# Line-statistics schedule in the mixer's vector loop, router logits placed in other PSUM banks, and an earlier first z load in the experts stage

A Trainium2 kernel in raw Bass, reviewed for correctness before it was run.

## The reference

~~~python
import numpy as np
import jax
import jax.numpy as jnp
def _softmax(x, axis=-1):
    return jax.nn.softmax(x, axis=axis)
def _gelu(x):
    return jax.nn.gelu(x, approximate=True)
def _silu(x):
    return jax.nn.silu(x)
def _sigmoid(x):
    return jax.nn.sigmoid(x)
def _layernorm(x, axis=-1, eps=1e-5):
    m = jnp.mean(x, axis=axis, keepdims=True)
    v = jnp.var(x, axis=axis, keepdims=True)
    return (x - m) / jnp.sqrt(v + eps)
def _scatter_add(tgt, idx, src, axis=0):
    return tgt.at[idx].add(src)
def _segment_sum(src, seg, n):
    return jax.ops.segment_sum(src, seg, n)
kernel_name = 'mk_metaformer_d1_conv_nchw128_debcff'
def setup_inputs(seed: int = 0):
    np.random.seed(seed)
    _w = jnp.asarray
    def _rec_inputs():
        import jax
        import jax.numpy as jnp
        _gk = jax.random.key(seed)
        x = 1.648e-05 + 1 * jax.random.normal(jax.random.fold_in(_gk, 1), (8, 128, 96, 96), jnp.float32)
        return x
    x = _rec_inputs()
    def _L0_conv_setup():
        import jax, jax.numpy as jnp
        import numpy as np
        B, DIM, H, W = (8, 128, 96, 96)
        EPS = 1e-05
        def _mixer(x, W_in, b_in, dw_w, dw_b, gamma, beta, W_out, b_out):
            d = x.shape[-1]
            uv = x @ W_in.T + b_in
            u, v = jnp.split(uv, 2, axis=-1)
            u = jax.nn.silu(u)
            v = jnp.swapaxes(v, 1, 2)
            v = jax.lax.conv_general_dilated(v, dw_w, window_strides=(1,), padding=[(3, 3)], dimension_numbers=('NCH', 'OIH', 'NCH'), feature_group_count=d) + dw_b[None, :, None]
            v = jax.nn.silu(jnp.swapaxes(v, 1, 2))
            y = u * v
            mu = jnp.mean(y, axis=-1, keepdims=True)
            var = jnp.mean((y - mu) ** 2, axis=-1, keepdims=True)
            y = (y - mu) * jax.lax.rsqrt(var + EPS) * gamma + beta
            return y @ W_out.T + b_out
        key = jax.random.key(seed)
        ks = jax.random.split(key, 4)
        d = DIM
        return {'x': jax.random.normal(ks[0], (B, d, H, W), jnp.float32), 'W_in': jax.random.normal(ks[1], (2 * d, d), jnp.float32) * d ** (-0.5), 'b_in': jnp.zeros((2 * d,), jnp.float32), 'dw_w': jax.random.normal(ks[2], (d, 1, 7), jnp.float32) * 0.3, 'dw_b': jnp.zeros((d,), jnp.float32), 'gamma': jnp.ones((d,), jnp.float32), 'beta': jnp.zeros((d,), jnp.float32), 'W_out': jax.random.normal(ks[3], (d, d), jnp.float32) * d ** (-0.5), 'b_out': jnp.zeros((d,), jnp.float32)}
    _L0_conv_all = _L0_conv_setup()
    _L0_conv_in = {k: v for k, v in _L0_conv_all.items() if k in ('W_in', 'b_in', 'dw_w', 'dw_b', 'gamma', 'beta', 'W_out', 'b_out', )}
    del _L0_conv_all
    def _L0_ffn_setup():
        import jax, jax.numpy as jnp
        import numpy as np
        B, N, D, C, E, K = (8, 8192, 128, 128, 8, 2)
        key = jax.random.key(seed)
        k0, k1, k2 = jax.random.split(key, 3)
        x = jax.random.normal(k0, (B, N, D), dtype=jnp.float32)
        router_w = jax.random.normal(k1, (D, E), dtype=jnp.float32) * 0.05
        router_b = jnp.zeros((E,), dtype=jnp.float32)
        expert_w = jax.random.normal(k2, (E, D, C), dtype=jnp.float32) * (1.0 / np.sqrt(D))
        expert_b = jnp.zeros((E, C), dtype=jnp.float32)
        return {'x': x, 'router_w': router_w, 'router_b': router_b, 'expert_w': expert_w, 'expert_b': expert_b}
    _L0_ffn_all = _L0_ffn_setup()
    _L0_ffn_in = {k: v for k, v in _L0_ffn_all.items() if k in ('router_w', 'router_b', 'expert_w', 'expert_b', )}
    del _L0_ffn_all
    return {
        "x": x,
        "L0_conv_W_in": _L0_conv_in["W_in"],
        "L0_conv_b_in": _L0_conv_in["b_in"],
        "L0_conv_dw_w": _L0_conv_in["dw_w"],
        "L0_conv_dw_b": _L0_conv_in["dw_b"],
        "L0_conv_gamma": _L0_conv_in["gamma"],
        "L0_conv_beta": _L0_conv_in["beta"],
        "L0_conv_W_out": _L0_conv_in["W_out"],
        "L0_conv_b_out": _L0_conv_in["b_out"],
        "L0_ffn_router_w": _L0_ffn_in["router_w"],
        "L0_ffn_router_b": _L0_ffn_in["router_b"],
        "L0_ffn_expert_w": _L0_ffn_in["expert_w"],
        "L0_ffn_expert_b": _L0_ffn_in["expert_b"],
    }
def reference(x, L0_conv_W_in, L0_conv_b_in, L0_conv_dw_w, L0_conv_dw_b, L0_conv_gamma, L0_conv_beta, L0_conv_W_out, L0_conv_b_out, L0_ffn_router_w, L0_ffn_router_b, L0_ffn_expert_w, L0_ffn_expert_b):
    import jax
    import jax.numpy as jnp
    def _L0_conv_ref(x, W_in, b_in, dw_w, dw_b, gamma, beta, W_out, b_out):
        import jax, jax.numpy as jnp
        import numpy as np
        B, DIM, H, W = (8, 128, 96, 96)
        EPS = 1e-05
        def _mixer(x, W_in, b_in, dw_w, dw_b, gamma, beta, W_out, b_out):
            d = x.shape[-1]
            uv = x @ W_in.T + b_in
            u, v = jnp.split(uv, 2, axis=-1)
            u = jax.nn.silu(u)
            v = jnp.swapaxes(v, 1, 2)
            v = jax.lax.conv_general_dilated(v, dw_w, window_strides=(1,), padding=[(3, 3)], dimension_numbers=('NCH', 'OIH', 'NCH'), feature_group_count=d) + dw_b[None, :, None]
            v = jax.nn.silu(jnp.swapaxes(v, 1, 2))
            y = u * v
            mu = jnp.mean(y, axis=-1, keepdims=True)
            var = jnp.mean((y - mu) ** 2, axis=-1, keepdims=True)
            y = (y - mu) * jax.lax.rsqrt(var + EPS) * gamma + beta
            return y @ W_out.T + b_out
        Bc, C, Hh, Ww = x.shape
        L = Hh * Ww
        s_lr = jnp.transpose(x, (0, 2, 3, 1)).reshape(Bc, L, C)
        s_tb = jnp.transpose(x, (0, 3, 2, 1)).reshape(Bc, L, C)
        seqs = jnp.concatenate([s_lr, s_tb, s_lr[:, ::-1], s_tb[:, ::-1]], axis=0)
        y = _mixer(seqs, W_in, b_in, dw_w, dw_b, gamma, beta, W_out, b_out)
        y_lr, y_tb, y_rl, y_bt = jnp.split(y, 4, axis=0)
        y_rl = y_rl[:, ::-1]
        y_bt = y_bt[:, ::-1]
        m_lr = jnp.transpose(y_lr.reshape(Bc, Hh, Ww, C), (0, 3, 1, 2))
        m_rl = jnp.transpose(y_rl.reshape(Bc, Hh, Ww, C), (0, 3, 1, 2))
        m_tb = jnp.transpose(y_tb.reshape(Bc, Ww, Hh, C), (0, 3, 2, 1))
        m_bt = jnp.transpose(y_bt.reshape(Bc, Ww, Hh, C), (0, 3, 2, 1))
        return (m_lr + m_tb + m_rl + m_bt) * 0.25
    def _L0_ffn_ref(x, router_w, router_b, expert_w, expert_b):
        import jax, jax.numpy as jnp
        import numpy as np
        B, N, D, C, E, K = (8, 8192, 128, 128, 8, 2)
        router_probs = jax.nn.softmax(x @ router_w + router_b, axis=-1)
        top_p, top_i = jax.lax.top_k(router_probs, K)
        top_p = top_p / jnp.sum(top_p, axis=-1, keepdims=True)
        expert_out = jnp.einsum('bnd,edc->bnec', x, expert_w) + expert_b
        gathered = jnp.take_along_axis(expert_out, top_i[..., None], axis=2)
        return jnp.einsum('bnk,bnkc->bnc', top_p, gathered)
    def _gn(v, G=32, eps=1e-5):
        B_, C_, H_, W_ = v.shape
        g = v.reshape(B_, G, C_ // G, H_, W_)
        m = jnp.mean(g, axis=(2, 3, 4), keepdims=True)
        s = jnp.var(g, axis=(2, 3, 4), keepdims=True)
        return ((g - m) / jnp.sqrt(s + eps)).reshape(v.shape)
    def _ln_c(v, eps=1e-6):
        m = jnp.mean(v, axis=1, keepdims=True)
        s = jnp.var(v, axis=1, keepdims=True)
        return (v - m) / jnp.sqrt(s + eps)
    def _ln_t(v, eps=1e-5):
        m = jnp.mean(v, axis=-1, keepdims=True)
        s = jnp.var(v, axis=-1, keepdims=True)
        return (v - m) / jnp.sqrt(s + eps)
    def _to_tokens(v):
        B_, C_, H_, W_ = v.shape
        return v.reshape(B_, C_, H_ * W_).transpose(0, 2, 1)
    def _from_tokens(t, like):
        B_, C_, H_, W_ = like.shape
        return t.transpose(0, 2, 1).reshape(B_, C_, H_, W_)
    x = x + _L0_conv_ref(_ln_c(x), L0_conv_W_in, L0_conv_b_in, L0_conv_dw_w, L0_conv_dw_b, L0_conv_gamma, L0_conv_beta, L0_conv_W_out, L0_conv_b_out)
    t = _to_tokens(x)
    t = t + _L0_ffn_ref(_ln_t(t), L0_ffn_router_w, L0_ffn_router_b, L0_ffn_expert_w, L0_ffn_expert_b)
    x = _from_tokens(t, x)
    return x
_drawn_inputs = setup_inputs
def setup_inputs(seed=0):
    import zlib
    import numpy as np
    out = dict(_drawn_inputs(seed))
    spreads = {'L0_conv_b_in': (0.0, 0.1),
     'L0_conv_dw_b': (0.0, 0.1),
     'L0_conv_gamma': (1.0, 0.2),
     'L0_conv_beta': (0.0, 0.1),
     'L0_conv_b_out': (0.0, 0.1),
     'L0_ffn_router_b': (0.0, 0.1),
     'L0_ffn_expert_b': (0.0, 0.1)}
    factors = {}
    for name, (base, spread) in spreads.items():
        noise = np.random.default_rng([zlib.crc32(name.encode()), seed]).standard_normal(out[name].shape)
        drawn = base * np.exp(spread * noise) if base else spread * noise
        out[name] = jnp.asarray(drawn.astype(out[name].dtype))
    for name, factor in factors.items():
        out[name] = (out[name] * factor).astype(out[name].dtype)
    return out
~~~

## The kernel before

This version passed the check below.

Parts that the change does not touch are left out, as marked.

~~~python
import concourse.bass as bass
from concourse import mybir
from contextlib import ExitStack
F32 = mybir.dt.float32
BF16 = mybir.dt.bfloat16
F16 = mybir.dt.float16
ALU = mybir.AluOpType
ACT = mybir.ActivationFunctionType
AX = mybir.AxisListType
B, C, H, W = 8, 128, 96, 96
N = H * W
TAPS = 7
HALO = TAPS // 2
LINE = 96
WIN = LINE + 2 * HALO
KV = WIN + 1
GL = LINE // 2
NG = 4
CH = 4
NCHK = GL // CH
OCT = 8
NOCT = C // OCT
LC = 4
NLC = GL // LC
LN1 = 3 * W
NLN1 = N // LN1
RSTD_ROWS = 3 * 32
START = 1
EPS_LNC, EPS_MIX, EPS_TOK = 1e-6, 1e-5, 1e-5
H_SCALE = 16.0
W_TOP = 16.0
T_TOP = 1024.0
BV_TOP = 64.0
ONE = 4096.0
ONE_F16 = 0x6C00
Z_SCALE = 64.0
TINY = 1e-18
E = 8
TB = 4 * W
NTB = N // TB
TT = N // 128
TPC = TB // 128
def build(nc, x, w_in, b_in, dw_w, dw_b, gamma, beta, w_out, b_out, router_w, router_b, expert_w, expert_b, out):
    x_v = x.rearrange("b c h w -> b c (h w)")
    out_v = out.rearrange("b c h w -> b c (h w)")
    z_rows = nc.dram_tensor("z_rows", [B, C, N], F32).ap()
    z_cols = nc.dram_tensor("z_cols", [B, C, N], F32).ap()
    top = ExitStack()
    with top:
        def keep(name, shape, dt=F32):
            return top.enter_context(nc.sbuf_tensor(name, shape, dt))
# ... lines 52 to 60 left out
        psum = [top.enter_context(nc.psum_tensor(f"bank{i}", [128, 512], F32)) for i in range(4)]
        pairs = [top.enter_context(nc.psum_tensor(f"pair{i}", [128, 2, 512], F32)) for i in range(2)]
        mixer(nc, locals())
        experts(nc, locals())
def rstd_rows(nc, dve, i, vr, vparts, var, eps, s_ln, s_inv, s_sqrt, s_root):
    step = [0]
    def link(ins):
        step[0] += 1
        ins.then_inc(s_ln, 1)
        dve.wait_ge(s_ln, i * LN_CHAIN + step[0])
    link(nc.vector.tensor_scalar(vr[:, 0, :], var, eps, None, ALU.add))
# ... lines 72 to 83 left out
LN_CHAIN = 9
def mixer(nc, g):
# ... lines 86 to 90 left out
    with ctx:
        def sb(name, shape, dt=F32):
            return ctx.enter_context(nc.sbuf_tensor(name, shape, dt))
        def sem(name):
            return ctx.enter_context(nc.semaphore(name))
        TL, HL = LINE * 2 * C, (H + 2 * HALO) * W
# ... lines 97 to 105 left out
        OVER = -(-(N - C * GL) // GL)
# ... lines 107 to 130 left out
        with wctx:
            def ws(name, shape, dt=F32):
                return wctx.enter_context(nc.sbuf_tensor(name, shape, dt))
# ... lines 134 to 156 left out
            SLOTS = 4
# ... lines 158 to 161 left out
            with nc.Block() as block:
                @block.sync
                def _(sp):
# ... lines 165 to 173 left out
                    for k in range(3):
                        for j in range(CH):
                            sp.dma_start(bu3[k:k + 1, j, :], bu_part[:, k, :]).then_inc(s_load, 16)
                    sp.wait_ge(s_load, 16 * (10 + 3 * CH))
                @block.gpsimd
                def _(pool):
                    step = [0]
                    def done(ins):
                        step[0] += 1
                        ins.then_inc(s_pc, 1)
                        pool.wait_ge(s_pc, step[0])
                    done(nc.gpsimd.memset(ident[:, :], 0.0))
# ... lines 186 to 211 left out
                def _(dve):
                    step = [0]
                    def done(ins):
                        step[0] += 1
                        ins.then_inc(s_dv, 1)
                        dve.wait_ge(s_dv, step[0])
                    dve.wait_ge(s_load, 16 * 10)
# ... lines 219 to 311 left out
                def _(pe):
# ... lines 313 to 333 left out
                    pe.wait_ge(s_dv, DVE_OUT)
                    nc.tensor.matmul(pair[0][:, 1, 0:2], ones_f, srow[:, 6:8], start=True, stop=True).then_inc(s_pe, 1)
                    pe.wait_ge(s_dv, DVE_SETUP)
                    for m in range(LINE):
                        if m >= SLOTS:
                            pe.wait_ge(s_ready if m % 2 else s_ac, (m - SLOTS) // 2 + 1)
                        nc.tensor.matmul(slot(m), zband[:, LINE - 1 - m:LINE - 1 - m + KV], tap_hl, start=True, stop=False)
                        nc.tensor.matmul(slot(m), last, cb_hl, start=False, stop=True).then_inc(s_pe, 1)
        XL = 8
# ... lines 343 to 376 left out
        UV = NG * NCHK
        CV = NG * NOCT
        with nc.Block() as block:
# ... lines 380 to 396 left out
            def _(pe):
                with pe.Fori(0, B) as i:
# ... lines 399 to 464 left out
                    def conv(q):
                        o8 = (q % NOCT) * OCT
                        if q % NOCT == 0:
                            pe.wait_ge(s_vl, START + i * UV + (q // NOCT + 1) * NCHK)
                            pe.wait_ge(s_zt, START + i * UV + q // NOCT * NCHK)
                        if q % NOCT >= 2:
                            pe.wait_ge(s_sv, i * CV + q - 1)
# ... lines 472 to 481 left out
                    def turn(k):
                        grp, ch = divmod(k, NCHK)
                        pe.wait_ge(s_z, i * NG * NLC + grp * NLC + ch * CH // LC + 1)
                        if ch >= 2:
                            pe.wait_ge(s_zt, START + i * UV + k - 1)
# ... lines 487 to 505 left out
            def _(act):
                with act.Fori(0, B) as i:
# ... lines 508 to 537 left out
                    for grp in range(NG):
# ... lines 539 to 543 left out
                        def scale_reversed(c):
                            act.wait_ge(s_r, i * NG * NLC + grp * NLC + c + 1)
                            for l in range(LC):
                                y = buf_b[0:LINE, :, c * LC + l]
# ... lines 548 to 550 left out
                        for k in range(grp * NCHK, (grp + 1) * NCHK):
# ... lines 552 to 554 left out
                            act.wait_ge(s_zst[k % 2], START + i * (16 * (UV // 2)) + 16 * (k // 2))
                            nc.scalar.activation(zt[:, k % 2, :], pair[k % 2][:, 0, 0:CH * LINE], ACT.Copy).then_inc(s_zt, 1)
                            if grp < NG - 1:
                                uv_out(k + NCHK)
# ... lines 559 to 564 left out
            def _(pool):
                for s in from_one:
                    pool.sem_inc(s, START)
                with pool.Fori(0, B) as i:
# ... lines 569 to 579 left out
                    for grp in range(NG):
                        for q in range(grp * NOCT, (grp + 1) * NOCT):
                            o8 = (q % NOCT) * OCT
                            pool.wait_ge(s_sv, i * CV + q + 1)
                            nc.gpsimd.tensor_tensor(y_f[0:LINE, o8:o8 + OCT, :].rearrange("p c g -> p (c g)"),
                                                    buf_b[0:LINE, o8:o8 + OCT, :].rearrange("p c g -> p (c g)"),
                                                    sv[0:LINE, q % 2, 0, :], ALU.mult).then_inc(s_yf, 1)
                        for c in range(NLC):
                            pool.wait_ge(s_mv, i * NG * NLC + grp * NLC + c + 1)
                            nc.gpsimd.tensor_tensor(rstd[0:LINE, c % 2, :, :], st[0:LINE, 5 + c % 2, :, :],
                                                    mhalf[0:LINE, 0:1].unsqueeze(2).to_broadcast([LINE, LC, 2]), ALU.pow
                                                    ).then_inc(s_r, 1)
                            pool.wait_ge(s_r, i * NG * NLC + grp * NLC + c + 1)
                            y = y_f[0:LINE, :, c * LC:(c + 1) * LC]
                            nc.gpsimd.tensor_tensor(y, y, rstd[0:LINE, c % 2, :, 0].unsqueeze(1).to_broadcast([LINE, C, LC]),
                                                    ALU.mult).then_inc(s_sc, 1)
            @block.vector
            def _(dve):
                with dve.Fori(0, B) as i:
                    CHAIN = NG * NLC * CHAIN_PER_CHUNK
                    chain = [0]
                    def signal(ins):
                        chain[0] += 1
                        ins.then_inc(s_ch, 1)
                    def settled():
                        dve.wait_ge(s_ch, i * CHAIN + chain[0])
                    def centre(n):
                        dve.wait_ge(s_mean, i * NLN1 + n + 1)
                        v = xc[:, n * LN1:(n + 1) * LN1]
                        nc.vector.tensor_tensor(v, v, vbank[n % 2][:, 0:LN1], ALU.subtract).then_inc(s_xc, 1)
                    def normal(n):
                        dve.wait_ge(s_bc, i * NLN1 + n + 1)
                        dve.wait_ge(s_hl, START + i * NLN1 + max(n - 1, 0))
                        nc.vector.tensor_tensor(hf[:, n % 2, :], xc[:, n * LN1:(n + 1) * LN1], vbank[n % 2][:, 0:LN1],
# ... lines 614 to 621 left out
                    nc.vector.memset(y_f[96:128, 0:OVER, :].rearrange("p c g -> p (c g)").bitcast(mybir.dt.uint32), ONE_F16
                                     ).then_inc(s_one, 1)
                    def v_low(k):
                        grp, ch = divmod(k, NCHK)
                        ls = slice(ch * CH, (ch + 1) * CH)
                        dve.wait_ge(s_vh, i * UV + k + 1)
                        nc.vector.tensor_tensor(buf_a[0:WIN, :, ls, 1].rearrange("p c g -> p g c"),
                                                vbank[k % 2][0:WIN, :].rearrange("p (g c) -> p g c", g=CH),
                                                buf_a[0:WIN, :, ls, 0].rearrange("p c g -> p g c"), ALU.subtract
                                                ).then_inc(s_vl, 1)
                    def line_stats(grp, c, between):
                        for l in range(LC):
                            for d, y in enumerate((y_f, buf_b)):
                                ins = nc.vector.bn_stats(stats[0:LINE, l, d, :], y[0:LINE, :, c * LC + l])
                        signal(ins)
                        between[0]()
                        settled()
                        s = [stats[0:LINE, :, :, n] for n in range(6)]
                        nc.vector.tensor_tensor(st[0:LINE, 0, :, :], s[1], s[4], ALU.subtract)
                        signal(nc.vector.tensor_tensor(st[0:LINE, 1, :, :], s[2], s[5], ALU.add))
                        between[1]()
                        settled()
                        signal(nc.vector.tensor_tensor(st[0:LINE, 2, :, :], st[0:LINE, 0, :, :], st[0:LINE, 0, :, :], ALU.mult))
                        settled()
                        signal(nc.vector.scalar_tensor_tensor(out=st[0:LINE, 3, :, :], in0=st[0:LINE, 2, :, :],
                                                              scalar=C / 4.0, in1=st[0:LINE, 1, :, :],
                                                              op0=ALU.mult, op1=ALU.add))
                        settled()
                        nc.vector.tensor_scalar(st[0:LINE, 5 + c % 2, :, :], st[0:LINE, 3, :, :],
                                                1.0 / (C * Z_SCALE ** 2), EPS_MIX / Z_SCALE ** 2,
                                                ALU.mult, ALU.add).then_inc(s_mv, 1)
                    def lines_out(grp, c):
                        dve.wait_ge(s_sc, i * NG * NLC + grp * NLC + c + 1)
                        dve.wait_ge(s_sb, i * NG * NLC + grp * NLC + c + 1)
                        y = y_f[0:LINE, :, c * LC:(c + 1) * LC]
                        last = nc.vector.tensor_tensor(y, y, buf_b[0:LINE, :, c * LC:(c + 1) * LC], ALU.add)
                        last.then_inc(s_z, 1)
                    for k in range(NCHK):
                        v_low(k)
                    for grp in range(NG):
                        for q in range(grp * NOCT, (grp + 1) * NOCT):
                            o8 = (q % NOCT) * OCT
                            dve.wait_ge(s_yf, i * CV + q + 1)
                            b = buf_b[0:LINE, o8:o8 + OCT, :].rearrange("p c g -> p (c g)")
                            nc.vector.tensor_tensor(b, b, sv[0:LINE, q % 2, 1, :], ALU.mult).then_inc(s_yr, 1)
                        dve.wait_ge(s_yr, START + i * CV + (grp + 1) * NOCT)
                        assert LC == CH
                        for c in range(NLC + 3):
                            def sum_lines():
                                if 2 <= c <= NLC + 1:
                                    lines_out(grp, c - 2)
                            def next_low():
                                if c >= 3 and grp < NG - 1:
                                    v_low((grp + 1) * NCHK + c - 3)
                            if c < NLC:
                                line_stats(grp, c, (next_low, sum_lines))
                            else:
                                sum_lines()
                                next_low()
                    assert chain[0] == CHAIN
CHAIN_PER_CHUNK = 4
V_SCALE = H_SCALE * W_TOP
DVE_NATURAL = 5 + TAPS + 2 + 5
DVE_EVAC = DVE_NATURAL + 20
DVE_GAMMA = DVE_EVAC + 3
BU_PARTS = DVE_GAMMA + 6
DVE_CENTRED = BU_PARTS + 6 + 8 + 4
DVE_OUT = DVE_CENTRED + 5
DVE_SETUP = DVE_OUT + 4
POOL_CONSTS = 19
def experts(nc, g):
    x_v, z_rows, z_cols, out_v = g["x_v"], g["z_rows"], g["z_cols"], g["out_v"]
    ident, mean_w, mhalf, var_sel, row_sel = g["ident"], g["mean_w"], g["mhalf"], g["var_sel"], g["row_sel"]
    wout_hi, wout_lo, proj_b, scales = g["wout_hi"], g["wout_lo"], g["proj_b"], g["scales"]
    bank, pair = g["psum"], g["pairs"]
    ctx = ExitStack()
    with ctx:
        def sb(name, shape, dt=F32):
            return ctx.enter_context(nc.sbuf_tensor(name, shape, dt))
        def sem(name):
            return ctx.enter_context(nc.semaphore(name))
# ... lines 703 to 727 left out
        srow = sb("factor_row", [1, 6])
        esc = sb("expert_factors", [128, 6])
        lg = sb("lg", [128, TT, E])
        oh = sb("oh", [128, TT, E])
        l2 = sb("l2", [128, TT, E])
        gate = sb("gate", [128, TT, E])
        m1 = sb("m1", [128, TT])
        m2 = sb("m2", [128, TT])
        acc = sb("acc", [128, 2, C])
        part = sb("part", [128, 2, 4, C])
        fin = sb("fin", [128, 2, C])
        res = sb("res", [128, 2, TB])
        s_load = sem("expert_weights_loaded")
        s_pc = sem("expert_pool_constants")
        s_dv = sem("expert_dve_step")
        s_pe = sem("expert_pe_step")
        ew = x1[:, 0:E * C].rearrange("p (e c) -> p e c", e=E)
        neg = x1[:, 7 * E * C:8 * E * C]
        pb_row = x1[0:1, 8 * E * C:8 * E * C + C]
        pb_res = x1[0:1, 8 * E * C + C:8 * E * C + 2 * C]
        pb_part = x1[0:1, 8 * E * C + 2 * C:8 * E * C + 4 * C].bitcast(BF16)[:, 0:3 * C].rearrange("p (k n) -> p k n", k=3)
        eb_row = x1[0:1, 2 * E * C:3 * E * C]
        eb_res = x1[0:1, 3 * E * C:4 * E * C]
        eb_part = x1[0:1, 4 * E * C:6 * E * C].bitcast(BF16)[:, 0:3 * E * C].rearrange("p (k n) -> p k n", k=3)
        with nc.Block() as block:
            @block.sync
            def _(sp):
                sp.dma_start(ew, g["expert_w"].rearrange("e d c -> d e c")).then_inc(s_load, 16)
                sp.dma_start(rw[:, :], g["router_w"]).then_inc(s_load, 16)
                sp.dma_start(rb_row[:, :], g["router_b"].rearrange("(a e) -> a e", a=1)).then_inc(s_load, 16)
                sp.dma_start(eb_row, g["expert_b"].rearrange("(a e) c -> a (e c)", a=1)).then_inc(s_load, 16)
                sp.wait_ge(s_dv, BIAS_PARTS)
                for k in range(3):
                    sp.dma_start(eb3[k:k + 1, :], eb_part[:, k, :]).then_inc(s_load, 16)
                    sp.dma_start(pb3[k:k + 1, :], pb_part[:, k, :]).then_inc(s_load, 16)
                sp.wait_ge(s_load, 16 * 10)
            @block.gpsimd
            def _(pool):
                nc.gpsimd.memset(ones3[:, :], 1.0).then_inc(s_pc, 1)
                nc.gpsimd.memset(ones_row[:, :], 1.0).then_inc(s_pc, 1)
                for e in range(E):
# ... lines 769 to 771 left out
            def _(pe):
                pe.wait_ge(s_load, 16 * 4)
                pe.wait_ge(s_pc, 2 + E)
                nc.tensor.matmul(bank[0][:, 0:E], ones_row[:, :], rb_row[:, :], start=True, stop=True)
                pe.wait_ge(s_dv, EX_NATURAL)
                nc.tensor.matmul(bank[2][0:1, 0:C], proj_b[:, :], ident[:, :], start=True, stop=True)
                for n in range(4):
                    mm = nc.tensor.matmul(bank[1][0:1, n * C:(n + 1) * C], mxs[:, n:n + 1], ident[:, :], start=True, stop=True)
                mm.then_inc(s_pe, 1)
                pe.wait_ge(s_dv, EX_FACTORS)
                nc.tensor.matmul(bank[3][:, 0:6], ones_row[:, :], srow[:, :], start=True, stop=True).then_inc(s_pe, 1)
            @block.vector
            def _(dve):
                step = [0]
                def done(ins):
                    step[0] += 1
                    ins.then_inc(s_dv, 1)
                    dve.wait_ge(s_dv, step[0])
                dve.wait_ge(s_load, 16 * 4)
# ... lines 791 to 802 left out
                for n in range(2):
                    done(nc.vector.tensor_scalar(srow[:, 3 * n:3 * n + 1], q[:, 2 + n:3 + n], T_TOP, None, ALU.mult))
                    done(nc.vector.tensor_scalar(srow[:, 3 * n + 1:3 * n + 2], q[:, 2 + n:3 + n], T_TOP * H_SCALE, None, ALU.mult))
                    done(nc.vector.tensor_scalar(srow[:, 3 * n + 2:3 * n + 3], q[:, n:n + 1], 1.0 / (T_TOP * H_SCALE), None,
                                                 ALU.mult))
                assert step[0] == EX_FACTORS
                dve.wait_ge(s_pe, 2)
                done(nc.vector.tensor_copy(esc[:, :], bank[3][:, 0:6]))
                done(nc.vector.tensor_scalar(eb_row, eb_row, esc[0:1, 1:2], None, ALU.mult))
                done(nc.vector.tensor_scalar(pb_row, bank[2][0:1, 0:C], scales[0:1, 6:7], Z_SCALE, ALU.mult, ALU.mult))
                for row, rest, parts in ((eb_row, eb_res, eb_part), (pb_row, pb_res, pb_part)):
                    done(nc.vector.tensor_copy(parts[:, 0, :], row))
# ... lines 815 to 817 left out
                    done(nc.vector.tensor_copy(parts[:, 2, :], row))
                assert step[0] == BIAS_PARTS
                done(nc.vector.tensor_scalar(x1[:, 0:E * C], x1[:, 0:E * C], esc[:, 0:1], None, ALU.mult))
                done(nc.vector.tensor_copy(ew_hi[:, :, :], ew))
                done(nc.vector.tensor_tensor(ew_lo[:, :, :], ew, ew_hi[:, :, :], ALU.subtract))
                done(nc.vector.tensor_scalar(rw[:, :], rw[:, :], esc[:, 3:4], None, ALU.mult))
                done(nc.vector.tensor_copy(rw_hi[:, :], rw[:, :]))
                done(nc.vector.tensor_tensor(rw_lo[:, :], rw[:, :], rw_hi[:, :], ALU.subtract))
                done(nc.vector.tensor_copy(rb[:, :], bank[0][:, 0:E]))
        s_zr = sem("z_rows_loaded")
        s_zc = sem("z_cols_loaded")
        XL = 8
        s_x = [sem(f"residual_x_loaded_{p}") for p in range(XL)]
        s_za = sem("z_summed")
        s_zh = sem("z_high_done")
        s_zl = sem("z_low_done")
        s_pj = sem("projected")
        s_x1 = sem("x1_done")
        s_mean = sem("token_mean_done")
        s_xc = sem("token_centred")
# ... lines 838 to 850 left out
        s_ex = sem("gate_exponent_done")
        s_gate = sem("gates_done")
        s_ea = sem("experts_0_3_done")
        s_eb = sem("experts_4_7_done")
# ... lines 855 to 862 left out
        TPB = TT // 2
        from_one = (s_x1, s_res, s_xc, s_pj, s_var, s_hf, s_tl, s_fin, s_tr, s_st[0], s_st[1])
        with nc.Block() as block:
            @block.sync
            def _(sp):
                def load_x(i, p):
                    sp.dma_start(x1[:, p * (N // XL):(p + 1) * (N // XL)],
                                 x_v[bass.ds(i, 1), :, p * (N // XL):(p + 1) * (N // XL)].rearrange("b c n -> (b c) n")
                                 ).then_inc(s_x[p], 16)
                def load_z(i):
                    sp.dma_start(zr[:, :], z_rows[bass.ds(i, 1), :, :].rearrange("b c n -> (b c) n")).then_inc(s_zr, 16)
                    sp.dma_start(zc[:, :, :].rearrange("p w h -> p (w h)"),
                                 z_cols[bass.ds(i, 1), :, :].rearrange("b c n -> (b c) n")).then_inc(s_zc, 16)
                def store(i, n):
                    sp.dma_start(out_v[bass.ds(i, 1), :, n * TB:(n + 1) * TB].rearrange("b c n -> (b c) n"),
                                 res[:, n % 2, :]).then_inc(s_st[n % 2], 16)
                load_z(0)
                for p in range(XL):
                    load_x(0, p)
                with sp.Fori(1, B) as i:
                    sp.wait_ge(s_hf, START + i * NTB)
                    load_z(i)
                    for n in range(NTB):
                        sp.wait_ge(s_res, START + i * NTB - NTB + n + 1)
                        store(i - 1, n)
                        if (n + 1) % (NTB // XL) == 0:
                            load_x(i, n // (NTB // XL))
                for n in range(NTB):
                    sp.wait_ge(s_res, START + (B - 1) * NTB + n + 1)
                    store(B - 1, n)
                for p in range(2):
# ... lines 894 to 897 left out
            def _(pe):
                with pe.Fori(0, B) as i:
# ... lines 900 to 908 left out
                    def mean(n):
                        pe.wait_ge(s_x1, START + i * NTB + n + 1)
                        pe.wait_ge(s_xc, START + i * NTB + n)
                        nc.tensor.matmul(bank[2][:, 0:TB], mean_w[:, :], x1[:, tb(n)], start=True, stop=True).then_inc(s_mean, 1)
                    def var(n):
                        pe.wait_ge(s_sq, i * NTB + n + 1)
                        nc.tensor.matmul(bank[3][0:RSTD_ROWS, 0:TB], var_sel[:, 31 - n:31 - n + RSTD_ROWS], sq[:, n % 2, :],
                                         start=(n == 0), stop=(n == NTB - 1)).then_inc(s_var, 1)
                    def spread(n):
                        if n >= 2:
                            pe.wait_ge(s_hf, START + i * NTB + n - 1)
                        else:
                            pe.wait_ge(s_root, i + 1)
                        nc.tensor.matmul(bank[n % 2][:, 0:TB], row_sel[:, n:n + 1].to_broadcast([RSTD_ROWS, 128]), vparts,
                                         start=True, stop=True).then_inc(s_bc, 1)
                    for n in range(NTB + 2):
                        if n < NTB:
                            project(n)
                        if 1 <= n <= NTB:
                            mean(n - 1)
                        if n >= 2:
                            var(n - 2)
                    for n in range(NTB):
                        spread(n)
                    pe.wait_ge(s_tl, START + (i + 1) * NTB)
                    for t in range(TT):
                        ts = slice(t * 128, (t + 1) * 128)
                        o = pair[0][:, t // TPB, (t % TPB) * E:(t % TPB + 1) * E]
                        for k, (a, b) in enumerate(((tok_hi, rw_hi), (tok_hi, rw_lo), (tok_lo, rw_hi))):
                            mm = nc.tensor.matmul(o, a[:, ts], b[:, :], start=(t % TPB == 0 and k == 0), stop=(k == 2),
                                                  skip_group_check=True)
                    mm.then_inc(s_rt, 1)
                    def expert(t):
                        ts = slice(t * 128, (t + 1) * 128)
                        for half, (free, done) in enumerate(((s_acc, s_ea), (s_part, s_eb))):
                            if t >= 2:
                                pe.wait_ge(free, i * TT + t - 1)
                            o = pair[half][:, t % 2, :]
                            es = slice(half * 4, half * 4 + 4)
                            nc.tensor.matmul(o, ones3[:, 0:128], eb3[:, half * 4 * C:(half + 1) * 4 * C], start=True, stop=False)
                            for k, (a, b) in enumerate(((tok_hi, ew_hi), (tok_hi, ew_lo), (tok_lo, ew_hi))):
                                mm = nc.tensor.matmul(o, a[:, ts], b[:, es, :].rearrange("p e c -> p (e c)"),
                                                      start=False, stop=(k == 2))
                            mm.then_inc(done, 1)
                    def turn(t):
                        pe.wait_ge(s_fin, START + i * TT + t + 1)
                        n = t // TPC
                        if t % TPC == 0:
                            if n >= 2:
                                pe.wait_ge(s_res, START + i * NTB + n - 1)
                        mm = nc.tensor.transpose(bank[n % 2][:, (t % TPC) * 128:(t % TPC + 1) * 128], fin[:, t % 2, :],
                                                 ident[:, :])
                        mm.then_inc(s_tr, 1)
                    pe.wait_ge(s_gate, i + 1)
                    for t in range(TT + 2):
                        if t < TT:
                            expert(t)
                        if t >= 2:
                            turn(t - 2)
            @block.scalar
            def _(act):
                with act.Fori(0, B) as i:
                    def z_high(n):
                        act.wait_ge(s_za, i * NTB + n + 1)
                        act.wait_ge(s_pj, START + i * NTB + max(n - 1, 0))
                        nc.scalar.activation(z_hi[:, n % 2, :], zr[:, tb(n)], ACT.Copy).then_inc(s_zh, 1)
                    def square(n):
                        act.wait_ge(s_xc, START + i * NTB + n + 1)
                        act.wait_ge(s_var, START + i * NTB + max(n - 1, 0))
                        nc.scalar.activation(sq[:, n % 2, :], zr[:, tb(n)], ACT.Square).then_inc(s_sq, 1)
                    def high(n):
                        act.wait_ge(s_hf, START + i * NTB + n + 1)
# ... lines 981 to 991 left out
                    nc.scalar.activation(gate[:, :, :], lg[:, :, :], ACT.Exp).then_inc(s_ex, 1)
                    act.wait_ge(s_gate, i + 1)
                    for t in range(TT):
                        act.wait_ge(s_eb, i * TT + t + 1)
# ... lines 996 to 1001 left out
            def _(pool):
                for s in from_one:
                    pool.sem_inc(s, START)
                with pool.Fori(0, B) as i:
# ... lines 1006 to 1017 left out
                    for t in range(TT):
                        pool.wait_ge(s_part, i * TT + t + 1)
                        p = part[:, t % 2, :, :]
                        nc.gpsimd.tensor_tensor(p[:, 0:2, :], p[:, 0:2, :], p[:, 2:4, :], ALU.add).then_inc(s_pl, 1)
                        pool.wait_ge(s_pl, i * (2 * TT) + 2 * t + 1)
                        nc.gpsimd.tensor_tensor(p[:, 0, :], p[:, 0, :], p[:, 1, :], ALU.add).then_inc(s_pl, 1)
                        pool.wait_ge(s_pl, i * (2 * TT) + 2 * t + 2)
                        pool.wait_ge(s_acc, i * TT + t + 1)
                        pool.wait_ge(s_tr, START + i * TT + max(t - 1, 0))
                        nc.gpsimd.tensor_tensor(fin[:, t % 2, :], p[:, 0, :], acc[:, t % 2, :], ALU.add).then_inc(s_fin, 1)
            @block.vector
            def _(dve):
                with dve.Fori(0, B) as i:
                    chain = [0]
                    def link(ins):
                        chain[0] += 1
                        ins.then_inc(s_ch, 1)
                        dve.wait_ge(s_ch, i * GATE_CHAIN + chain[0])
                    def z_sum(n):
                        if n == 0:
                            dve.wait_ge(s_zr, i * 16 + 16)
                            dve.wait_ge(s_zc, i * 16 + 16)
                        rows = TB // W
                        v = zr[:, tb(n)].rearrange("p (h w) -> p h w", w=W)
                        nc.vector.tensor_tensor(v, v, zc[:, :, n * rows:(n + 1) * rows].rearrange("p w h -> p h w"), ALU.add
                                                ).then_inc(s_za, 1)
                    def residual(n):
                        dve.wait_ge(s_x[n // (NTB // XL)], i * 16 + 16)
                        dve.wait_ge(s_pj, START + i * NTB + n + 1)
                        nc.vector.scalar_tensor_tensor(out=x1[:, tb(n)], in0=bank[n % 2][:, 0:TB], scalar=scales[:, 7:8],
                                                       in1=x1[:, tb(n)], op0=ALU.mult, op1=ALU.add).then_inc(s_x1, 1)
                    def centre(n):
                        dve.wait_ge(s_mean, i * NTB + n + 1)
                        nc.vector.tensor_tensor(zr[:, tb(n)], x1[:, tb(n)], bank[2][:, 0:TB], ALU.subtract
                                                ).then_inc(s_xc, 1)
                    def normal(n):
                        dve.wait_ge(s_bc, i * NTB + n + 1)
                        dve.wait_ge(s_tl, START + i * NTB + max(n - 1, 0))
                        nc.vector.tensor_tensor(hf[:, n % 2, :], zr[:, tb(n)], bank[n % 2][:, 0:TB], ALU.mult).then_inc(s_hf, 1)
                    for n in range(NTB + 2):
                        if n < NTB:
# ... lines 1059 to 1063 left out
                    dve.wait_ge(s_var, START + (i + 1) * NTB)
                    rstd_rows(nc, dve, i, vr, vparts, bank[3][0:RSTD_ROWS, 0:TB], EPS_TOK, s_ln, s_inv, s_sqrt, s_root)
                    for n in range(NTB):
                        normal(n)
                    dve.wait_ge(s_rt, i + 1)
                    wide = [128, TT, E]
                    ob = order[:, :].unsqueeze(1).to_broadcast(wide)
                    def spread(t):
                        return t[:, :].unsqueeze(2).to_broadcast(wide)
                    for half in range(2):
                        ts = slice(half * TPB, (half + 1) * TPB)
                        last = nc.vector.tensor_scalar(lg[:, ts, :].rearrange("p t e -> p (t e)"),
                                                       pair[0][:, half, 0:TPB * E], esc[:, 5:6], None, ALU.mult)
                    link(last)
                    link(nc.vector.tensor_tensor(lg[:, :, :], lg[:, :, :], rb[:, :].unsqueeze(1).to_broadcast(wide), ALU.add))
                    def first_largest(src, m, dst):
                        link(nc.vector.tensor_reduce(m[:, :], src[:, :, :], AX.X, ALU.max))
                        link(nc.vector.tensor_tensor(dst[:, :, :], src[:, :, :], spread(m), ALU.is_equal))
                        link(nc.vector.tensor_tensor(dst[:, :, :], dst[:, :, :], ob, ALU.mult))
                        link(nc.vector.tensor_reduce(m2[:, :], dst[:, :, :], AX.X, ALU.max))
                        link(nc.vector.tensor_tensor(dst[:, :, :], ob, spread(m2), ALU.is_equal))
                    first_largest(lg, m1, oh)
                    link(nc.vector.scalar_tensor_tensor(out=l2[:, :, :].rearrange("p t e -> p (t e)"),
                                                        in0=oh[:, :, :].rearrange("p t e -> p (t e)"), scalar=-1e30,
                                                        in1=lg[:, :, :].rearrange("p t e -> p (t e)"),
                                                        op0=ALU.mult, op1=ALU.add))
                    nc.vector.tensor_tensor(lg[:, :, :], lg[:, :, :], spread(m1), ALU.subtract).then_inc(s_ge, 1)
                    dve.wait_ge(s_ge, i + 1)
                    first_largest(l2, m1, l2)
                    link(nc.vector.tensor_tensor(oh[:, :, :], oh[:, :, :], l2[:, :, :], ALU.add))
                    dve.wait_ge(s_ex, i + 1)
                    link(nc.vector.tensor_tensor(gate[:, :, :], gate[:, :, :], oh[:, :, :], ALU.mult))
                    link(nc.vector.tensor_reduce(m1[:, :], gate[:, :, :], AX.X, ALU.add))
                    link(nc.vector.reciprocal(m2[:, :], m1[:, :]))
                    link(nc.vector.tensor_scalar(m2[:, :], m2[:, :], esc[:, 2:3], None, ALU.mult))
                    nc.vector.tensor_tensor(gate[:, :, :], gate[:, :, :], spread(m2), ALU.mult).then_inc(s_gate, 1)
                    dve.wait_ge(s_gate, i + 1)
                    assert chain[0] == GATE_CHAIN
                    def gated(t):
                        dve.wait_ge(s_ea, i * TT + t + 1)
                        dve.wait_ge(s_fin, START + i * TT + max(t - 1, 0))
                        a = acc[:, t % 2, :]
                        nc.vector.tensor_scalar(a, pair[0][:, t % 2, 0:C], gate[:, t, 0:1], None, ALU.mult).then_inc(s_gs, 1)
                        for e in range(1, 4):
                            dve.wait_ge(s_gs, i * (3 * TT) + 3 * t + e)
                            last = nc.vector.scalar_tensor_tensor(out=a, in0=pair[0][:, t % 2, e * C:(e + 1) * C],
                                                                  scalar=gate[:, t, e:e + 1], in1=a,
                                                                  op0=ALU.mult, op1=ALU.add)
                            last.then_inc(s_gs if e < 3 else s_acc, 1)
                    def result(n):
                        dve.wait_ge(s_tr, START + i * TT + (n + 1) * TPC)
# ... lines 1115 to 1117 left out
                    LAG = TPC + 3
# ... lines 1119 to 1124 left out
EX_NATURAL = 6
EX_FACTORS = EX_NATURAL + 10
BIAS_PARTS = EX_FACTORS + 13
GATE_CHAIN = 2 + 1 + 5 + 1 + 5 + 1 + 3
_INS = ['x', 'L0_conv_W_in', 'L0_conv_b_in', 'L0_conv_dw_w', 'L0_conv_dw_b', 'L0_conv_gamma', 'L0_conv_beta',
        'L0_conv_W_out', 'L0_conv_b_out', 'L0_ffn_router_w', 'L0_ffn_router_b', 'L0_ffn_expert_w', 'L0_ffn_expert_b']
def kernel(**inputs):
# ... lines 1132 to 1137 left out
    for name in _INS:
        a = _np.ascontiguousarray(inputs[name])
        arrays[f"in_{name}"] = a
        args.append(nc.dram_tensor(f"in_{name}", a.shape, _mybir.dt.from_np(a.dtype), kind="ExternalInput").ap())
    args.append(nc.dram_tensor("out_0", (B, C, H, W), F32, kind="ExternalOutput").ap())
# ... lines 1143 to 1146 left out
~~~

## The change

The mixer's vector stream returns to a plain chain in which each statistics step waits for its predecessor, with line sums one chunk behind and the next group's low halves two chunks behind. In the experts stage the router logits move from the expert accumulator pair to banks 2 and 3, which are idle by then. The tensor engine can then start the first two expert products while the vector engine still forms the gates. The first image's z load is issued in the weight-setup block, so it overlaps the weight preparation.

~~~diff
--- before.py
+++ after.py
@@ -597,12 +597,11 @@
             def _(dve):
                 with dve.Fori(0, B) as i:
                     CHAIN = NG * NLC * CHAIN_PER_CHUNK
                     chain = [0]
-                    def signal(ins):
+                    def link(ins):
                         chain[0] += 1
                         ins.then_inc(s_ch, 1)
-                    def settled():
                         dve.wait_ge(s_ch, i * CHAIN + chain[0])
                     def centre(n):
                         dve.wait_ge(s_mean, i * NLN1 + n + 1)
                         v = xc[:, n * LN1:(n + 1) * LN1]
@@ -628,26 +627,20 @@
                         nc.vector.tensor_tensor(buf_a[0:WIN, :, ls, 1].rearrange("p c g -> p g c"),
                                                 vbank[k % 2][0:WIN, :].rearrange("p (g c) -> p g c", g=CH),
                                                 buf_a[0:WIN, :, ls, 0].rearrange("p c g -> p g c"), ALU.subtract
                                                 ).then_inc(s_vl, 1)
-                    def line_stats(grp, c, between):
+                    def line_stats(grp, c):
                         for l in range(LC):
                             for d, y in enumerate((y_f, buf_b)):
                                 ins = nc.vector.bn_stats(stats[0:LINE, l, d, :], y[0:LINE, :, c * LC + l])
-                        signal(ins)
-                        between[0]()
-                        settled()
+                        link(ins)
                         s = [stats[0:LINE, :, :, n] for n in range(6)]
                         nc.vector.tensor_tensor(st[0:LINE, 0, :, :], s[1], s[4], ALU.subtract)
-                        signal(nc.vector.tensor_tensor(st[0:LINE, 1, :, :], s[2], s[5], ALU.add))
-                        between[1]()
-                        settled()
-                        signal(nc.vector.tensor_tensor(st[0:LINE, 2, :, :], st[0:LINE, 0, :, :], st[0:LINE, 0, :, :], ALU.mult))
-                        settled()
-                        signal(nc.vector.scalar_tensor_tensor(out=st[0:LINE, 3, :, :], in0=st[0:LINE, 2, :, :],
-                                                              scalar=C / 4.0, in1=st[0:LINE, 1, :, :],
-                                                              op0=ALU.mult, op1=ALU.add))
-                        settled()
+                        link(nc.vector.tensor_tensor(st[0:LINE, 1, :, :], s[2], s[5], ALU.add))
+                        link(nc.vector.tensor_tensor(st[0:LINE, 2, :, :], st[0:LINE, 0, :, :], st[0:LINE, 0, :, :], ALU.mult))
+                        link(nc.vector.scalar_tensor_tensor(out=st[0:LINE, 3, :, :], in0=st[0:LINE, 2, :, :],
+                                                            scalar=C / 4.0, in1=st[0:LINE, 1, :, :],
+                                                            op0=ALU.mult, op1=ALU.add))
                         nc.vector.tensor_scalar(st[0:LINE, 5 + c % 2, :, :], st[0:LINE, 3, :, :],
                                                 1.0 / (C * Z_SCALE ** 2), EPS_MIX / Z_SCALE ** 2,
                                                 ALU.mult, ALU.add).then_inc(s_mv, 1)
                     def lines_out(grp, c):
@@ -664,21 +657,17 @@
                             dve.wait_ge(s_yf, i * CV + q + 1)
                             b = buf_b[0:LINE, o8:o8 + OCT, :].rearrange("p c g -> p (c g)")
                             nc.vector.tensor_tensor(b, b, sv[0:LINE, q % 2, 1, :], ALU.mult).then_inc(s_yr, 1)
                         dve.wait_ge(s_yr, START + i * CV + (grp + 1) * NOCT)
-                        assert LC == CH
-                        for c in range(NLC + 3):
-                            def sum_lines():
-                                if 2 <= c <= NLC + 1:
-                                    lines_out(grp, c - 2)
-                            def next_low():
-                                if c >= 3 and grp < NG - 1:
-                                    v_low((grp + 1) * NCHK + c - 3)
+                        per = LC // CH
+                        for c in range(NLC + 2):
                             if c < NLC:
-                                line_stats(grp, c, (next_low, sum_lines))
-                            else:
-                                sum_lines()
-                                next_low()
+                                line_stats(grp, c)
+                            if 1 <= c <= NLC:
+                                lines_out(grp, c - 1)
+                            if c >= 2 and grp < NG - 1:
+                                for k in range((c - 2) * per, (c - 1) * per):
+                                    v_low((grp + 1) * NCHK + k)
                     assert chain[0] == CHAIN
 CHAIN_PER_CHUNK = 4
 V_SCALE = H_SCALE * W_TOP
 DVE_NATURAL = 5 + TAPS + 2 + 5
@@ -738,8 +727,10 @@
         fin = sb("fin", [128, 2, C])
         res = sb("res", [128, 2, TB])
         s_load = sem("expert_weights_loaded")
         s_pc = sem("expert_pool_constants")
+        s_zr = sem("z_rows_loaded")
+        s_zc = sem("z_cols_loaded")
         s_dv = sem("expert_dve_step")
         s_pe = sem("expert_pe_step")
         ew = x1[:, 0:E * C].rearrange("p (e c) -> p e c", e=E)
         neg = x1[:, 7 * E * C:8 * E * C]
@@ -748,15 +739,20 @@
         pb_part = x1[0:1, 8 * E * C + 2 * C:8 * E * C + 4 * C].bitcast(BF16)[:, 0:3 * C].rearrange("p (k n) -> p k n", k=3)
         eb_row = x1[0:1, 2 * E * C:3 * E * C]
         eb_res = x1[0:1, 3 * E * C:4 * E * C]
         eb_part = x1[0:1, 4 * E * C:6 * E * C].bitcast(BF16)[:, 0:3 * E * C].rearrange("p (k n) -> p k n", k=3)
+        def load_z(sp, i):
+            sp.dma_start(zr[:, :], z_rows[bass.ds(i, 1), :, :].rearrange("b c n -> (b c) n")).then_inc(s_zr, 16)
+            sp.dma_start(zc[:, :, :].rearrange("p w h -> p (w h)"),
+                         z_cols[bass.ds(i, 1), :, :].rearrange("b c n -> (b c) n")).then_inc(s_zc, 16)
         with nc.Block() as block:
             @block.sync
             def _(sp):
                 sp.dma_start(ew, g["expert_w"].rearrange("e d c -> d e c")).then_inc(s_load, 16)
                 sp.dma_start(rw[:, :], g["router_w"]).then_inc(s_load, 16)
                 sp.dma_start(rb_row[:, :], g["router_b"].rearrange("(a e) -> a e", a=1)).then_inc(s_load, 16)
                 sp.dma_start(eb_row, g["expert_b"].rearrange("(a e) c -> a (e c)", a=1)).then_inc(s_load, 16)
+                load_z(sp, 0)
                 sp.wait_ge(s_dv, BIAS_PARTS)
                 for k in range(3):
                     sp.dma_start(eb3[k:k + 1, :], eb_part[:, k, :]).then_inc(s_load, 16)
                     sp.dma_start(pb3[k:k + 1, :], pb_part[:, k, :]).then_inc(s_load, 16)
@@ -823,10 +819,8 @@
                 done(nc.vector.tensor_scalar(rw[:, :], rw[:, :], esc[:, 3:4], None, ALU.mult))
                 done(nc.vector.tensor_copy(rw_hi[:, :], rw[:, :]))
                 done(nc.vector.tensor_tensor(rw_lo[:, :], rw[:, :], rw_hi[:, :], ALU.subtract))
                 done(nc.vector.tensor_copy(rb[:, :], bank[0][:, 0:E]))
-        s_zr = sem("z_rows_loaded")
-        s_zc = sem("z_cols_loaded")
         XL = 8
         s_x = [sem(f"residual_x_loaded_{p}") for p in range(XL)]
         s_za = sem("z_summed")
         s_zh = sem("z_high_done")
@@ -868,21 +862,16 @@
                 def load_x(i, p):
                     sp.dma_start(x1[:, p * (N // XL):(p + 1) * (N // XL)],
                                  x_v[bass.ds(i, 1), :, p * (N // XL):(p + 1) * (N // XL)].rearrange("b c n -> (b c) n")
                                  ).then_inc(s_x[p], 16)
-                def load_z(i):
-                    sp.dma_start(zr[:, :], z_rows[bass.ds(i, 1), :, :].rearrange("b c n -> (b c) n")).then_inc(s_zr, 16)
-                    sp.dma_start(zc[:, :, :].rearrange("p w h -> p (w h)"),
-                                 z_cols[bass.ds(i, 1), :, :].rearrange("b c n -> (b c) n")).then_inc(s_zc, 16)
                 def store(i, n):
                     sp.dma_start(out_v[bass.ds(i, 1), :, n * TB:(n + 1) * TB].rearrange("b c n -> (b c) n"),
                                  res[:, n % 2, :]).then_inc(s_st[n % 2], 16)
-                load_z(0)
                 for p in range(XL):
                     load_x(0, p)
                 with sp.Fori(1, B) as i:
                     sp.wait_ge(s_hf, START + i * NTB)
-                    load_z(i)
+                    load_z(sp, i)
                     for n in range(NTB):
                         sp.wait_ge(s_res, START + i * NTB - NTB + n + 1)
                         store(i - 1, n)
                         if (n + 1) % (NTB // XL) == 0:
@@ -932,9 +921,9 @@
                         spread(n)
                     pe.wait_ge(s_tl, START + (i + 1) * NTB)
                     for t in range(TT):
                         ts = slice(t * 128, (t + 1) * 128)
-                        o = pair[0][:, t // TPB, (t % TPB) * E:(t % TPB + 1) * E]
+                        o = bank[2 + t // TPB][:, (t % TPB) * E:(t % TPB + 1) * E]
                         for k, (a, b) in enumerate(((tok_hi, rw_hi), (tok_hi, rw_lo), (tok_lo, rw_hi))):
                             mm = nc.tensor.matmul(o, a[:, ts], b[:, :], start=(t % TPB == 0 and k == 0), stop=(k == 2),
                                                   skip_group_check=True)
                     mm.then_inc(s_rt, 1)
@@ -958,9 +947,8 @@
                                 pe.wait_ge(s_res, START + i * NTB + n - 1)
                         mm = nc.tensor.transpose(bank[n % 2][:, (t % TPC) * 128:(t % TPC + 1) * 128], fin[:, t % 2, :],
                                                  ident[:, :])
                         mm.then_inc(s_tr, 1)
-                    pe.wait_ge(s_gate, i + 1)
                     for t in range(TT + 2):
                         if t < TT:
                             expert(t)
                         if t >= 2:
@@ -1072,9 +1060,9 @@
                         return t[:, :].unsqueeze(2).to_broadcast(wide)
                     for half in range(2):
                         ts = slice(half * TPB, (half + 1) * TPB)
                         last = nc.vector.tensor_scalar(lg[:, ts, :].rearrange("p t e -> p (t e)"),
-                                                       pair[0][:, half, 0:TPB * E], esc[:, 5:6], None, ALU.mult)
+                                                       bank[2 + half][:, 0:TPB * E], esc[:, 5:6], None, ALU.mult)
                     link(last)
                     link(nc.vector.tensor_tensor(lg[:, :, :], lg[:, :, :], rb[:, :].unsqueeze(1).to_broadcast(wide), ALU.add))
                     def first_largest(src, m, dst):
                         link(nc.vector.tensor_reduce(m[:, :], src[:, :, :], AX.X, ALU.max))
~~~

## The check

The check is the build for the chip, then a run in the instruction-level simulator with its race detector on. The run must end, and the outputs must be finite and agree with the reference within bounds. The ways it can end:

A. it passes
B. a data race: two accesses to the same memory (SBUF, PSUM or DRAM) that nothing orders, a PSUM bank conflict among them
C. a semaphore race: a wait that different increments can meet, or an increment or clear that is not ordered with a wait and can change what the wait sees
D. deadlock or hang: instructions wait on each other for ever, whether the build finds the cycle, the simulator stops, or the run times out
E. NaN or inf turns up in an output or on the way
F. wrong values: finite, but they differ from the reference by more than the check allows
G. a read of memory that was never written or still holds another tile's data, or an access out of bounds
H. the build refuses the kernel: no space, an operand or instruction that the hardware rules do not allow, or a check of the builder such as low-precision accumulation
I. the chip stops the program with an error

## The review, before the run

**Router banks (most consequential change).** The logits now go to `bank[2 + t // TPB]`. TPB = 36, so each bank takes 36·8 = 288 of its 512 columns.
- The last earlier reader of bank 2 is `centre`. `var(n)` waits on `s_sq`, whose producer `square` waits for `s_xc >= START + i*NTB + n + 1`. PE is therefore behind every centre before it reaches the router.
- The last earlier reader of bank 3 is `rstd_rows`. `spread(0)` waits on `s_root`, which lies behind that read.
- PE also waits for `s_tl` over all NTB blocks before the router.
- `start` is set only at t = 0 and t = 36, the first write in each bank. It covers all 128 partitions, so the remaining columns find clear bits and overwrite. This is the PSUM page's idiom for several groups in one bank. Bank 3's earlier 96-row `var` group is closed.

**Next trip's writes to banks 2 and 3.** `mean(0)` waits for `s_x1 >= START + (i+1)*NTB + 1`. That residual follows both logit copies in the DVE stream, and `link(last)` has waited on the second copy. `var(0)` comes later still. Safe.

**Removed `pe.wait_ge(s_gate, i + 1)`.** It protected logits held in `pair[0]`, and no logits are there now.
- `expert(0)` and `expert(1)` have no wait of their own. Their slots were last read by tokens 70 and 71 of the previous image.
- PE's last `turn(71)` waited for `s_fin`. Pool raises that only after `s_acc` and, through `s_pl`, after `s_part`, so both readers are finished.
- From t = 2 the waits `i*TT + t - 1` hold.
- DVE and ACT keep their own `s_gate` waits before reading `gate`.
- `turn(0)` writes bank 0 behind `s_fin`, which follows all `normal` reads.
- While DVE reads banks 2 and 3, PE writes only the pair banks, so there is no bank collision.

**Early `load_z(sp, 0)`.** It writes `zr` and `zc`, while the visible setup scratch (`ew`, `neg`, `eb_*`, `pb_*`) all lies in `x1`.
- `s_zr` and `s_zc` now exist before the setup block and gain 16 per image. DVE still waits for `i*16 + 16`.
- `s_load` still counts 4 + 6 = 10 transfers.
- The transfer may cross the block boundary, but its consumer waits on its semaphore.
- The next load comes behind `s_hf >= START + i*NTB`, so two loads never share the count.
- The DRAM source is the mixer's output. The old load had no wait of its own either; the mixer's final store waits must cover the stores.

**Mixer counts.** `link` is called four times per chunk, so CHAIN = 4·12·4 = 192 and the assert holds. `per` = 1. With c in 0..13, `lines_out` covers chunks 0..11 and `v_low` covers 0..11.

**Mixer order and deadlock.** Between `s_mv` of chunks c and c+1, the old stream ran `v_low(c-2)` and then `lines_out(c-1)`. The new stream runs the same two in the opposite order.
- `lines_out(c-1)` needs Pool's scaling and ACT's `scale_reversed(c-1)`. ACT can be held before that by the uv evacuation of next-group chunk c-3.
- With two `vbank`s, that evacuation needs `v_low(c-5)` and, through `turn(c-3)`, `lines_out(c-3)`, both already issued. No cycle appears.
- `v_low(c-2)` still follows `s_mv` of chunk c, as before.

**Mixer buffer reuse.** `st[5 + c%2]` and `rstd[c%2]` are rewritten after `lines_out(c-2)`, which waited for both `s_sc` and `s_sb`. `stats` and `st[0..3]` are separated by the links. ACT overwrites a `buf_b` chunk with the next group's u only after that chunk's transpose, which follows `s_z`.

**Numerics.** The arithmetic is unchanged; only placement and order move.

**Least trusted place.** The early z load, because the setup block's omitted DVE lines and the mixer's final store waits are not visible. Next is the omitted PE and ACT interleaving in the mixer.

Chances: A 88%, B 4%, C 1%, D 3%, E 0.5%, F 1.5%, G 1%, H 0.7%, I 0.3%.

Forecast: A

## The result

The version passed the check.

## Which parts matter

Each of these was run through the same check:

- the change without its part at lines 827 to 875 (from `s_zr = sem("z_rows_loaded")`) of the kernel before: was refused by the build ("AssertionError: semaphore name "z_rows_loaded" already allocated /   line 1137, in kernel: build(nc, *args) /   line 64, in build: experts(nc, locals())")
- the change without its part at lines 936 to 1076 (from `o = pair[0][:, t // TPB, (t % TPB) * E:(t % TPB + 1) * E]`) of the kernel before: passed the check

## Why

The change has three separable pieces, and the passing run covers all three together.

**Logits in banks 2 and 3.** The new target is `bank[2 + t // TPB]`. TT is 72 and TPB is 36, so each bank takes 36·8 = 288 of its 512 columns.

Before that write in PE order stands `pe.wait_ge(s_tl, START + (i + 1) * NTB)`. DVE runs all `centre` calls, then `rstd_rows`, then `normal`. The low halves follow from `normal`'s results, so DVE's reads of both banks are over.

On the next trip `mean` waits for `s_x1`. DVE raises it in `residual`, after it has copied both logit halves out and waited in `link(last)`.

The flag `start=(t % TPB == 0 and k == 0)` opens each bank once, on all 128 partitions. A flag true only at t = 0 would leave bank 3 with bits set by `var` on its 96 partitions, and there the logits of tiles from t = 36 on would add to what `var` left. That slip was not run.

**The removed `s_gate` wait on PE.** It kept `expert(0)` off `pair[0]` while DVE copied logits out. With no logits there, nothing in that pair needs it.

The first two tokens of an image have no wait of their own in `expert`. PE's last `turn` of the previous image waited for `s_fin`, which Pool raises after waiting for `s_part` and `s_acc`. Both readers of the pair slots are therefore done. Readers of `gate` keep their own `s_gate` waits.

Removing the wait while leaving the logits in `pair[0]` would let PE overwrite what DVE still reads; this was not run. The run without the part at lines 936 to 1076 passed, but that range also spans the removed wait. It shows that the old placement with its wait also works, not what the mixture does.

**The early `load_z(sp, 0)`.** It writes `zr` and `zc`, while the setup scratch views that are printed (`ew`, `neg`, `pb_*`, `eb_*`) lie in `x1`. It counts on `s_zr` and `s_zc`, so `s_load` keeps its ten transfers and its first wait of `16 * 4` still means four weight loads. Had the z load used `s_load`, z completions could have filled that count early; this was not run.

The consumer `z_sum` waits for `i * 16 + 16` on both semaphores, and the old `load_z(0)` is gone. Later loads stand behind `s_hf`.

The run without the part at lines 827 to 875 was refused with `semaphore name "z_rows_loaded" already allocated`. That shows only that the two semaphore definitions must move rather than be repeated. It stopped before any load could run twice.

**The mixer's chain.** `link` runs four times per chunk, 4·12·4 = 192 = CHAIN. With `per` = 1 and c from 0 to 13, `lines_out` and `v_low` each cover chunks 0 to 11.

The slot `st[5 + c % 2]` is rewritten in `line_stats(grp, c)`. `lines_out(grp, c - 2)` was issued one trip earlier and waited for `s_sc` and `s_sb`, so Pool and ACT are done with chunk c - 2. The old lag of two kept the same order because `sum_lines` ran inside `line_stats`, before that write. Keeping `c - 2` after the call would have removed this order; not run.

**What stays open.** The mixer's final stores to `z_rows` and `z_cols`, and parts of ACT's and PE's mixer loops, are left out above. For the order of those stores before the earlier load, and for the absence of a cycle in the mixer, the passing run is the evidence. No run isolates the mixer hunks.

## On a chip

The pass says nothing of speed: no time is shown for the earlier z load, the earlier expert products or the plainer statistics chain. The PSUM page of the Trainium skill says two engines in one bank and quadrant at once raise an error without stalling. By the code, semaphores keep PE and DVE apart in banks 2 and 3, but no chip run is shown.

## The review in hindsight

The forecast was right. The deciding step was to treat the moved logits and the removed wait as one change: "It protected logits held in `pair[0]`, and no logits are there now." The review then traced the first two tokens of an image back through `turn(71)`, `s_fin`, `s_acc` and `s_part`, which closes the slots that `expert` writes without a wait of its own.

The recount of `lines_out` and `v_low`, and the observation that `lines_out(c-2)` precedes the rewrite of `st[5 + c%2]`, were also sound.

One link was weaker than it needed to be. For bank 3 the review said `spread(0)` "waits on `s_root`, which lies behind that read", but how the rest of `rstd_rows` uses the bank is not printed. The full wait on `s_tl`, which it also listed, is the stronger order, because `normal` follows the whole of `rstd_rows` in DVE's stream.

## What to carry to other kernels

When a wait is deleted, name every buffer it guarded, and check what still orders the accesses to each of them, on the first trips too, where slot waits are skipped. When results move to another PSUM bank, check the bank's last reader, its next writer and the first matmul's clearing flag, since the PSUM page of the Trainium skill says stale bits give wrong sums without an error. When a load moves ahead of its old block, give it its own semaphore, move the definition rather than repeat it, and check that its source is already written and that nothing in the block it now overlaps uses its destination.
